# Causal rotary attention followed by a Sinkhorn-routed two-expert feed-forward layer

A Trainium2 kernel in Tile, and a series of changes to it. Each change is traced through the code, then its result is given.

The kernel projects queries, keys and values for each batch. It finds row maxima of the scores in `row_max`, then `attend` forms transposed scores in PSUM, applies `AF.Exp` into `pT` and accumulates values in `ps_ac`. In the unit loop, generators for projection, `finish` and `route` are advanced in small steps between attention steps by two `Lane` objects, and they draw their PSUM tiles from the single-slot `bg` tag. After the unit loop the last half is finished with `alone=True`, and the experts run on gathered rows with weights split into high and low parts. Tile derives the semaphores from tile accesses, and slots of a tag pass from one tile to the next in code order.

## The inputs

The reference program's inputs, by name, type and shape:

~~~text
L0_attn_x: float32 [4, 1024, 256]
L0_attn_Wq_down: float32 [256, 1024]
L0_attn_Wk_down: float32 [256, 1024]
L0_attn_Wv_down: float32 [256, 1024]
L0_attn_Wq_up_c: float32 [64, 8]
L0_attn_Wq_up_e: float32 [64, 8]
L0_attn_Wk_up_c: float32 [64, 8]
L0_attn_Wk_up_e: float32 [64, 8]
L0_attn_Wv_up: float32 [64, 16]
L0_attn_Wc: float32 [256, 256]
L0_ffn_router_w: float32 [8, 256]
L0_ffn_router_b: float32 [8]
L0_ffn_temperature: float32 [1]
L0_ffn_wg: float32 [8, 256, 512]
L0_ffn_wp: float32 [8, 256, 512]
L0_ffn_wo: float32 [8, 512, 256]
~~~

## The kernel

This version passes the check below. Parts that the changes do not touch are left out, as marked.

~~~python
import math
from contextlib import ExitStack
import concourse.bass as bass
import concourse.tile as tile
from concourse import mybir
from concourse.masks import make_identity
from concourse._compat import with_exitstack
F32 = mybir.dt.float32
F32R = mybir.dt.float32r
BF16 = mybir.dt.bfloat16
I32 = mybir.dt.int32
AF = mybir.ActivationFunctionType
ALU = mybir.AluOpType
AX = mybir.AxisListType
N_MX, N_ST, N_BG = (2,2,1)
R_BUFS, X1_BUFS, PT_BUFS, SIDE, SCAT = (1,2,3,0.035,0.07)
EO = 6
SIDE3 = 0.2
BUD3 = ((8,0,8,0),(4,4,8,8))
YB = 2
XG = 2
SCAT3 = 0.4
DZ = 3
HB = 6
SURE = 3
NMX = 1
NDV = 2
HOLE = (0,8)
PR = (200,0,0)
LEAD = 44
PSUM = bass.MemoryType.PSUM
DRAM = bass.MemoryType.DRAM
P = 128
EPS_LN = 1e-5
EPS_GATE = 1e-8
MASKED = -1e30
SINKHORN_ITERS = 3
# ... lines 38 to 54 left out
):
    nc = tc.nc
    B, T, C = x_in.shape
    DH = ups_in.shape[2] // 2
    DHE = DH // 2
    H = C // DH
    E, _, FF = wg_in.shape
    NB = T // P
    CC = C // P
    HG = 4
    NG = H // HG
    QC = 512
    NQC = T // QC
    BPQ = QC // P
    VW = DH + 1
    SLOT = 32
    NROW = 6 * DH
    NFC = FF // P
    scale = 1.0 / math.sqrt(DH)
    BT = B * T
    ER = 512
    SR = 256
    REGION = BT + SR
    NOVER = (2 * BT - 4 * ER + 2 * (SR - 1)) // SR
    NLIST = (E - 1) * REGION + 2 * ER + NOVER * SR
    NLIST += -NLIST % P
    const = ctx.enter_context(tc.tile_pool(name="const", bufs=1))
    sinkp = ctx.enter_context(tc.tile_pool(name="sinkp", bufs=2))
    small = ctx.enter_context(tc.tile_pool(name="small", bufs=4))
    ps_mx = ctx.enter_context(tc.tile_pool(name="ps_mx", bufs=N_MX, space=PSUM))
    ps_st = ctx.enter_context(tc.tile_pool(name="ps_st", bufs=N_ST, space=PSUM))
    ps_bg = ctx.enter_context(tc.tile_pool(name="ps_bg", bufs=N_BG, space=PSUM))
    ps_ac = ctx.enter_context(tc.tile_pool(name="ps_ac", bufs=1, space=PSUM))
    dram = ctx.enter_context(tc.tile_pool(name="dram", bufs=1, space=DRAM))
    work = ctx.enter_context(tc.tile_pool(name="work", bufs=1))
    actx = ctx.enter_context(ExitStack())
    attn = actx.enter_context(tc.tile_pool(name="attn", bufs=1, side="right"))
    exps = actx.enter_context(tc.tile_pool(name="exps", bufs=PT_BUFS, side="right"))
    pctx = ctx.enter_context(ExitStack())
    proj = pctx.enter_context(tc.tile_pool(name="proj", bufs=1))
    def mx_tile(name):
        return ps_mx.tile([P, 2 * QC], F32, tag="mx", name=name)
    def bg_tile(name):
        return ps_bg.tile([P, QC], F32, tag="bg", name=name)
    def st_tile(name):
        return ps_st.tile([P, QC], F32, tag="st", name=name)
    turn, spare = [0], []
    def any_tile(name):
        turn[0] += 1
        if not (turn[0] % 7) % 2:
            if not spare:
                both = mx_tile(name)
                spare.append(both[:, QC:])
                return both[:, :QC]
            return spare.pop()
        return (bg_tile, st_tile, st_tile)[turn[0] % 7 // 2](name)
    nc.scalar.preload_act_table_set("natural_log_exp_and_others")
    NST = 3
    qs = [attn.tile([P, NQC, HG, QC], BF16, name=f"qs{i}") for i in range(NST)]
    ks = [attn.tile([P, NQC, HG, QC], BF16, name=f"ks{i}") for i in range(NST)]
    va = [attn.tile([P, NB, H * VW + SLOT - VW], F32, name=f"va{i}") for i in range(2)]
# ... lines 116 to 118 left out
    ups = small.tile([P, 3, 2 * DH], F32, tag="up", name="ups", bufs=1)
# ... lines 120 to 122 left out
    def load_x(b, half):
        t = proj.tile([P, CC, QC], F32, tag="x_half", name=f"xh{b}_{half}")
        nc.sync.dma_start(
            out=t, in_=x_t[b, :, half * QC : (half + 1) * QC].rearrange("(c p) t -> p c t", p=P)
        )
        x_half[b, half] = t
    load_x(0, 0)
    nc.sync.dma_start(out=down[1], in_=downs[1])
    rope = proj.tile([P, 4, T], F32, name="rope")
# ... lines 132 to 136 left out
    ident = const.tile([P, P], F32, name="ident")
    make_identity(nc, ident)
    mask = const.tile([P, T], BF16, name="mask")
# ... lines 140 to 144 left out
    reach = const.tile([P, P], F32, name="reach")
# ... lines 146 to 149 left out
    neg_half = const.tile([P, BPQ], F32, name="neg_half")
# ... lines 151 to 155 left out
    wqk_h = proj.tile([P, CC, 4 * P], F32R, name="wqk_h")
    wqk_l = proj.tile([P, CC, 4 * P], F32R, name="wqk_l")
    wv_h = proj.tile([P, CC, C], F32R, name="wv_h")
    wv_l = proj.tile([P, CC, C], F32R, name="wv_l")
    wc_sb = const.tile([P, CC, C], F32, name="wc_sb")
    rwT = const.tile([P, CC, E], F32, name="rwT")
    rb_sb = const.tile([P, E], F32, name="rb_sb")
    rtemp = const.tile([P, 1], F32, name="rtemp")
    def split(hi, lo, src, sub=None):
        nc.scalar.copy(hi, src)
        (sub or nc.vector).tensor_tensor(lo, src, hi.bitcast(F32), ALU.subtract)
    def mm3(ps, terms):
        n = len(terms)
        for i, (sh, sl, mh, ml) in enumerate(terms):
            nc.tensor.matmul(ps, lhsT=sh, rhs=mh, start=(i == 0), stop=False)
            nc.tensor.matmul(ps, lhsT=sh, rhs=ml, start=False, stop=False)
            nc.tensor.matmul(ps, lhsT=sl, rhs=mh, start=False, stop=(i == n - 1))
    for n in range(3):
# ... lines 174 to 180 left out
        wT = proj.tile([P, QC], F32, tag="r", name=f"wT{n}", bufs=R_BUFS)
# ... lines 182 to 199 left out
    WAIT = -1.0
    attended = {}
    parts = {}
    def project(b, half, tile_):
        if half == 0:
            parts[b] = dram.tile([2, NQC, 3, DH, H, QC], BF16, name=f"parts{b}", tag="parts", bufs=2)
# ... lines 206 to 210 left out
        hi = proj.tile([P, CC, QC], F32R, tag="xT_h", name=f"xT_h{n}")
        lo = proj.tile([P, CC, QC], F32R, tag="xT_l", name=f"xT_l{n}")
# ... lines 213 to 217 left out
        def chunk(k):
            ps = tile_(f"qk_ps{n}_{k}")
            cut = slice(k * P, (k + 1) * P)
            mm3(ps, [(wqk_h[:, c, cut], wqk_l[:, c, cut], hi[:, c], lo[:, c]) for c in range(CC)])
            return ps
        def store(k, src, sub, rows):
            lv = proj.tile([P, 3, QC], BF16, tag=f"lv{k}", name=f"lv{n}_{k}")
            nc.scalar.copy(lv[:, 0], src)
            r = proj.tile([P, QC], F32, tag="r", name=f"r{n}_{k}", bufs=R_BUFS)
# ... lines 227 to 240 left out
        for o in range(2):
            ps = chunk(o)
            for of, tag, row in ((own, "own", 2 * o), (others, "oth", 3 - 2 * o)):
                t = proj.tile([P, QC], F32, tag=f"{tag}{o}", name=f"{tag}{n}_{o}", bufs=R_BUFS)
# ... lines 245 to 271 left out
    def stack(unit, g):
        b, gs, qcs = unit
        i = units.index(unit) % NST
        def of(tiles, h, half):
            return tiles[i][:, gs.index(g) if qcs == (0,) else half, h]
        return (lambda h, half: of(qs, h, half)), (lambda h, half: of(ks, h, half))
    queued = [None]
    def load_stack(unit, halves=None):
        b, gs, qcs = unit
        i = units.index(unit) % NST
        for gi, g in enumerate(gs):
            heads = slice(g * HG, (g + 1) * HG)
            for c, qk_parts in enumerate(((0, 0), (0, 1), (0, 2), (1, 0), (1, 1), (2, 0))):
                for qk, tiles in enumerate((qs, ks)):
                    wanted = halves or (range(qcs[-1] + 1) if qk else qcs)
                    f0, f1 = wanted[0], wanted[-1] + 1
                    s0 = gi if qcs == (0,) else f0
                    rows = tiles[i][:NROW].rearrange("(d c) f h t -> d c f (h t)", c=6)
                    queued[0] = nc.sync.dma_start(
                        out=rows[:, c, s0 : s0 + f1 - f0],
                        in_=parts[b][qk, f0:f1, qk_parts[qk], :, heads].rearrange("f d h t -> d f (h t)"),
                    )
    def row_max(unit):
        b, gs, qcs = unit
        for g, half in [(g, qc) for g in gs for qc in qcs]:
            q, k = stack(unit, g)
            n = f"{b}_{g}_{half}"
            mx = work.tile([P, HG * BPQ], F32, tag="mx", name=f"mx{n}", bufs=2)
            for h in range(HG):
                for t in range(BPQ):
                    if half or t % 2 == 0:
                        both = mx_tile(f"s{n}_{h}_{t}")
                    at = 0 if half else t % 2 * QC
                    w = half * QC + (t + 1) * P
                    for k0 in range(0, w, QC):
                        m = min(w - k0, QC)
                        nc.tensor.matmul(
                            both[:, at + k0 : at + k0 + m], lhsT=q(h, half)[:NROW, t * P : (t + 1) * P],
                            rhs=k(h, k0 // QC)[:NROW, :m], start=True, stop=True,
                        )
                        if k0 + m == w:
                            dump = work.tile([P, T], BF16, tag="dump", name=f"d{n}_{h}_{t}", bufs=1)
                            nc.vector.tensor_tensor_reduce(
                                out=dump[:, :w], in0=both[:, at : at + w], in1=mask[:, T - w :], scale=1.0,
                                scalar=MASKED, op0=ALU.add, op1=ALU.max,
                                accum_out=mx[:, h * BPQ + t : h * BPQ + t + 1],
                            )
                        yield
            R = HG * BPQ
            tp = bg_tile(f"mxT{n}")
            nc.tensor.transpose(tp[:R, :P], mx, ident)
            nm = work.tile([R, 2, P], BF16, tag="nm", name=f"nm{n}", bufs=2)
            nc.scalar.activation(nm[:, 0], tp[:R, :P], AF.Copy, scale=-1.0)
            nc.vector.scalar_tensor_tensor(nm[:, 1], tp[:R, :P], -1.0, nm[:, 0], ALU.mult, ALU.subtract)
            i = units.index(unit) % NST
            at = gs.index(g) if qcs == (0,) else half
            for j in range(2):
                nc.scalar.dma_start(
                    out=qs[i][NROW + j : NROW + j + 1, at].rearrange("o h t -> o (h t)"), in_=nm[:, j]
                )
            yield 0
# ... lines 333 to 336 left out
    def in_turn(ins):
        if diagonal[0] is not None:
            tc.add_manual_dep(
                ins.ins, diagonal[0].ins.name,
                mybir.DependencyInfo(mybir.DependencyClass.NoSync, mybir.DependencyReason.SCHED_ONLY),
                reason="the attention goes first",
            )
    def attend(unit):
        b, gs, qcs = unit
        for g in gs:
            if qcs == (0,):
                y = late_pool[0].tile([P, QC], F32, name=f"yT{b}_{g}_0")
            else:
                y = work.tile([P, T], F32, tag=f"yT{g}", name=f"yT{b}_{g}", bufs=2 if g == 0 else 1)
# ... lines 351 to 354 left out
        def values(g, qc, kb, lo, pT):
            nkb = (qc + 1) * BPQ
            if kb == 0:
                acc[g, qc] = ps_ac.tile([P, QC], F32, tag="ac", name=f"y{b}_{g}_{qc}")
            for h in (HG - 1, *range(HG - 1)):
                at = (g * HG + h) * VW
                nc.tensor.matmul(
                    acc[g, qc][SLOT * h : SLOT * (h + 1), lo:], lhsT=va[b % 2][:, kb, at : at + SLOT],
                    rhs=pT[:, h, lo:], start=(kb == 0), stop=(kb == nkb - 1),
                )
            if kb == nkb - 1:
                nc.scalar.copy(yT[b, g, qc], acc[g, qc])
        for g, qc in [(g, qc) for g in gs for qc in qcs]:
            q, k = stack(unit, g)
            for kb in range((qc + 1) * BPQ):
                lo = max(0, kb * P - qc * QC)
                n = f"{b}_{g}_{qc}_{kb}"
                pT = exps.tile([P, HG, QC], F32, tag="pT", name=f"pT{n}")
                late = unit in units[len(units) - NMX :]
                w = QC - lo
                m = QC // w if w < 3 * P else 1
                for h in range(HG):
                    two = late and m == 1 and h < 2
                    if two and h == 0:
                        both = mx_tile(f"sT{n}_{h}")
                    if two:
                        st = both[:, h * QC :]
                    elif h % m == 0:
                        st = st_tile(f"sT{n}_{h}")
                    nc.tensor.matmul(
                        st[:, h % m * w : (h % m + 1) * w],
                        lhsT=k(h, kb // BPQ)[: NROW + 2, kb % BPQ * P : (kb % BPQ + 1) * P],
                        rhs=q(h, qc)[: NROW + 2, lo:], start=True, stop=True,
                    )
                    if two and h:
                        nc.scalar.activation(
                            pT[:, :2, lo:], both.rearrange("p (h t) -> p h t", t=QC)[:, :, :w], AF.Exp, scale=scale
                        )
                    elif not two and h % m == m - 1:
                        nc.scalar.activation(
                            pT[:, h + 1 - m : h + 1, lo:], st[:, : m * w].rearrange("p (h t) -> p h t", t=w),
                            AF.Exp, scale=scale,
                        )
                    yield
                if kb >= qc * BPQ:
                    block = pT[:, :, lo : lo + P]
                    if unit in units[len(units) - NDV :]:
                        nc.vector.tensor_tensor(
                            block, block, reach.unsqueeze(1).to_broadcast([P, HG, P]), ALU.min
                        )
                    else:
                        diagonal[0] = nc.gpsimd.affine_select(
                            out=block, in_=block, pattern=[[0, HG], [1, P]], compare_op=ALU.is_ge,
                            fill=0.0, base=0, channel_multiplier=-1,
                        )
                behind.append((g, qc, kb, lo, pT))
                if len(behind) >= PT_BUFS:
                    values(*behind.pop(0))
# ... lines 413 to 416 left out
    pairs = dram.tile([NLIST, 4], I32, name="pairs")
    results = dram.tile([BT + ER, C], F32, name="results")
    x1_rows = dram.tile([BT, C], F32, name="x1_rows")
    rank = const.tile([P, E], F32, name="rank")
    base = const.tile([P, E], F32, name="base")
    floor = const.tile([P, E], F32, name="floor")
    for e in range(E):
        nc.gpsimd.memset(rank[:, e : e + 1], float(E - e))
        nc.gpsimd.memset(base[:, e : e + 1], float(e * REGION))
        nc.gpsimd.memset(floor[:, e : e + 1], float(e * REGION + ER))
    ones = const.tile([P, P], F32, name="ones")
    nc.gpsimd.memset(ones, 1.0)
    ones_b = const.tile([P, P], BF16, name="ones_b")
    nc.gpsimd.memset(ones_b, 1.0)
    before = const.tile([P, P], BF16, name="before")
# ... lines 432 to 436 left out
    slot_i = const.tile([1, NOVER], I32, name="slot_i")
    nc.gpsimd.iota(slot_i, pattern=[[1, NOVER]], base=0, channel_multiplier=0)
    slot_no = const.tile([1, NOVER], F32, name="slot_no")
    nc.gpsimd.tensor_copy(slot_no, slot_i)
    def prepare():
# ... lines 442 to 444 left out
        PER = NLIST // P
        no_pair = exps.tile([P, HG * QC], F32, tag="pT", name="no_pair")
        no_pair = no_pair[:, : 4 * PER].bitcast(I32).rearrange("p (n w) -> p n w", w=4)
        nc.gpsimd.iota(no_pair[:, :, 3], pattern=[[1, PER]], base=0, channel_multiplier=PER)
        nc.vector.tensor_single_scalar(no_pair[:, :, 0], no_pair[:, :, 3], ER - 1, ALU.bitwise_and)
        nc.vector.tensor_single_scalar(no_pair[:, :, 1], no_pair[:, :, 0], BT, ALU.bitwise_or)
        nc.vector.memset(no_pair[:, :, 2:4], 0)
        nc.gpsimd.dma_start(out=pairs.rearrange("(p n) w -> p n w", p=P), in_=no_pair)
        none = exps.tile([P, HG * QC], F32, tag="pT", name="none")[:, :C]
        nc.vector.memset(none, 0.0)
        nc.gpsimd.dma_start(
            out=results[BT:].rearrange("(n p) c -> p n c", p=P),
            in_=none.unsqueeze(1).to_broadcast([P, ER // P, C]),
        )
        nc.sync.dma_start(out=rwT, in_=router_w.rearrange("(c p) e -> p c e", p=P))
        nc.sync.dma_start(out=rb_sb, in_=router_b.partition_broadcast(P))
        nc.sync.dma_start(out=rtemp, in_=temperature.partition_broadcast(P))
        nc.vector.tensor_scalar_max(rtemp, rtemp, 0.1)
# ... lines 463 to 465 left out
    def layernorm(x, n):
        mv = small.tile([P, BPQ, 2], F32, tag="mv", name=f"mv_{n}", bufs=2)
        for i in range(BPQ):
            st = small.tile([P, 6], F32, tag="bnst", name=f"bnst_{n}_{i}")
            nc.vector.bn_stats(st, x[:, i, :])
            nc.vector.bn_aggr(mv[:, i, :], st)
        rstd = small.tile([P, BPQ], F32, tag="rstd", name=f"rstd_{n}", bufs=2)
        nc.gpsimd.tensor_scalar_add(rstd, mv[:, :, 1], EPS_LN)
# ... lines 474 to 479 left out
    def apart(what, kind, ins, others):
        seen = no_deps.setdefault(what, {})
        for o in others:
            for i in seen.get(o, ()):
                tc.declare_no_dep(ins.ins, i, reason="they touch rows of their own")
        seen.setdefault(kind, []).append(ins.ins)
    logits = {}
    def early_pool():
        return tc.tile_pool(name="early", bufs=1, reuse_waits="tile")
    def ffn_pool():
        return tc.tile_pool(name="ffn", bufs=1, side="right", reuse_waits="tile")
    def finish(b, halves=range(NQC), alone=False):
        if b not in logits:
            logits[b] = sinkp.tile([P, NB, E], F32, tag="lg", name=f"lg{b}")
        lg = logits[b]
        for half in halves:
            n = f"{b}_{half}"
            x1 = work.tile([P, BPQ, C], F32, tag="x1", name=f"x1_{n}", bufs=X1_BUFS)
            with tc.issue_after(queued[0].ins):
                nc.sync.dma_start(
                    out=x1, in_=x_in[b, half * QC : (half + 1) * QC].rearrange("(n p) c -> p n c", p=P)
                )
            yns, zTs, pos, xTs, rts = {}, {}, {}, {}, {}
            def own_tile(name):
                turn[0] += 1
                if not alone or turn[0] % 3 == 1:
                    return bg_tile(name)
                if turn[0] % 3 == 0:
                    return ps_ac.tile([P, QC], F32, tag="ac", name=name)
                return mx_tile(name)[:, :QC]
            def f_normal(i):
                tp = (st_tile if alone else bg_tile)(f"yt_ps{n}_{i}")
                for g in range(NG):
                    nc.tensor.transpose(
                        tp[:, g * P : (g + 1) * P], yT[b, g, half][:, i * P : (i + 1) * P], ident
                    )
                yv = tp.rearrange("p (h s) -> p h s", s=SLOT)
                rec = small.tile([P, H], F32, tag="rec", name=f"rec{n}_{i}")
                nc.vector.reciprocal(rec, yv[:, :, DH])
                yn = yns[i] = work.tile([P, H, DH], F32, tag="yn", name=f"yn{n}_{i}", bufs=YB)
                nc.vector.tensor_tensor(
                    yn, yv[:, :, :DH], rec.unsqueeze(2).to_broadcast([P, H, DH]), ALU.mult
                )
            def f_turn(i, src, of, name):
                if i % 2 == 0:
                    of[i // 2] = own_tile(f"{name}_ps{n}_{i}")
                tp = of[i // 2][:, i % 2 * C : (i % 2 + 1) * C]
                for c in range(CC):
                    nc.tensor.transpose(tp[:, c * P : (c + 1) * P], src[:, c * P : (c + 1) * P], ident)
                pool, bufs = (early, BPQ) if alone else (work, YB)
                zT = zTs[i] = pool.tile([P, CC, P], F32, tag="zT", name=f"{name}{n}_{i}", bufs=bufs)
                nc.scalar.copy(zT, tp.rearrange("p (c n) -> p c n", c=CC))
            def f_out(i):
                if i % 2 == 0:
                    pos[i // 2] = own_tile(f"po{n}_{i}")
                po = pos[i // 2][:, i % 2 * C : (i % 2 + 1) * C]
                for c in range(CC):
                    nc.tensor.matmul(
                        po, lhsT=zTs[i][:, c, :], rhs=wc_sb[:, c, :], start=(c == 0), stop=(c == CC - 1)
                    )
                nc.vector.tensor_tensor(x1[:, i, :], x1[:, i, :], po, ALU.add)
            def f_score(i):
                if i % 2 == 0:
                    rts[i // 2] = own_tile(f"rt{n}_{i}")
                rt = rts[i // 2]
                for c in range(CC):
                    nc.tensor.matmul(
                        rt[:, i % 2 * E : (i % 2 + 1) * E], lhsT=zTs[i][:, c, :], rhs=rwT[:, c, :],
                        start=(c == 0), stop=(c == CC - 1),
                    )
                if i % 2:
                    at = half * BPQ + i - 1
                    nc.vector.tensor_tensor(
                        lg[:, at : at + 2], rt[:, : 2 * E].rearrange("p (n e) -> p n e", e=E),
                        rb_sb.unsqueeze(1).to_broadcast([P, 2, E]), ALU.add,
                    )
            wide = BPQ if alone else 2
            for i0 in range(0, BPQ, wide):
                for i in range(i0, i0 + wide):
# ... lines 559 to 567 left out
            r0 = b * T + half * QC
            store = nc.sync if alone else nc.gpsimd
            ins = store.dma_start(
                out=x1_rows[r0 : r0 + QC].rearrange("(n p) c -> p n c", p=P), in_=x1
# ... lines 572 to 579 left out
            for i0 in range(0, BPQ, wide):
# ... lines 581 to 583 left out
                for i in range(i0, i0 + wide):
                    f_score(i)
                    yield 0.3
            dst = lg[:, half * BPQ : (half + 1) * BPQ, :]
            nc.vector.tensor_scalar(dst, dst, rtemp, None, ALU.mult)
            yield 0.1
    def per_block(ap):
        return ap.unsqueeze(2).to_broadcast([P, NB, E])
    def per_expert(ap):
        return ap.unsqueeze(1).to_broadcast([P, NB, E])
    def route(b):
        lg = logits[b]
        def tiny(name):
            return sinkp.tile([P, NB], F32, tag=name, name=f"{name}{b}")
        def wide(name):
            return sinkp.tile([P, NB, E], F32, tag=name, name=f"{name}{b}")
        for it in range(SINKHORN_ITERS):
            m = tiny("sk_m")
            nc.vector.tensor_reduce(m, lg, AX.X, ALU.max)
            yield 0.0
            nc.vector.tensor_tensor(lg, lg, per_block(m), ALU.subtract)
            yield 0.0
            ex = wide("sk_ex")
            nc.scalar.activation(ex, lg, AF.Exp)
            yield 0.0
            s = tiny("sk_s")
# ... lines 610 to 613 left out
            yield 0.0
            nc.vector.tensor_tensor(lg, lg, per_block(ls), ALU.subtract)
            yield 0.0
            pm = sinkp.tile([P, E], F32, tag="sk_pm", name=f"sk_pm{b}_{it}")
            nc.vector.tensor_reduce(pm, lg.rearrange("p n e -> p e n"), AX.X, ALU.max)
            yield 0.0
            tp = bg_tile(f"sk_tp{b}_{it}")
# ... lines 621 to 626 left out
            es = sinkp.tile([P, E], F32, tag="sk_es", name=f"sk_es{b}_{it}")
# ... lines 628 to 630 left out
            nm = sinkp.tile([E, 1], F32, tag="sk_nm", name=f"sk_nm{b}_{it}")
            nc.vector.tensor_reduce(nm, tp[:E, :P], AX.X, ALU.max, negate=True)
            yield 0.0
            wt = sinkp.tile([E, P], F32, tag="sk_wt", name=f"sk_wt{b}_{it}")
            nc.scalar.activation(wt, tp[:E, :P], AF.Exp, bias=nm)
            dm = sinkp.tile([E, E], F32, tag="sk_dm", name=f"sk_dm{b}_{it}")
            nc.vector.tensor_scalar(dm, ident[:E, :E], nm, None, ALU.mult)
            yield 0.0
            ws = sinkp.tile([E, P], F32, tag="sk_ws", name=f"sk_ws{b}_{it}")
            ct = sinkp.tile([E, 1], F32, tag="sk_ct", name=f"sk_ct{b}_{it}")
# ... lines 641 to 645 left out
            cl = sinkp.tile([E, 1], F32, tag="sk_cl", name=f"sk_cl{b}_{it}")
            nc.scalar.activation(cl, ct, AF.Ln)
            yield 0.0
            dg = sinkp.tile([E, E], F32, tag="sk_dg", name=f"sk_dg{b}_{it}")
# ... lines 650 to 696 left out
        ent = sinkp.tile([P, NB, 2, 4], I32, tag="ent", name=f"ent{b}")
# ... lines 698 to 707 left out
        both = sinkp.tile([P, NB, E], BF16, tag="so_m", name=f"so_m{b}")
        nc.vector.tensor_tensor(both, picks[0], picks[1], ALU.add)
        yield 0.0
        sums = sinkp.tile([P, E], F32, tag="so_s", name=f"so_s{b}")
        nc.vector.tensor_reduce(sums, both.rearrange("p n e -> p e n"), AX.X, ALU.add)
        mf = both.rearrange("p n e -> p (n e)")
        NE = NB * E
# ... lines 715 to 730 left out
        at = sinkp.tile([P, 2, NB], F32, tag="so_a", name=f"so_a{b}")
# ... lines 732 to 737 left out
        ati = sinkp.tile([P, 2, NB], I32, tag="so_i", name=f"so_i{b}")
# ... lines 739 to 752 left out
    def tab(name, shape):
        return small.tile([1, *shape], F32, tag=name, name=name, bufs=1)
# ... lines 755 to 758 left out
    def lay_out():
# ... lines 760 to 762 left out
        needi = small.tile([1, E], I32, tag="needi", name="needi", bufs=1)
# ... lines 764 to 792 left out
        tables["slots"] = small.tile([1, 2, NOVER], I32, tag="ti", name="ti", bufs=1)
        nc.vector.tensor_copy(tables["slots"], table)
        tables["filled"] = small.tile([1, 1], I32, name="filled", bufs=1)
        nc.vector.tensor_copy(tables["filled"], upto[:, E - 1 :])
        yield 0.0
    def value(r, s, top):
        return nc.values_load(
            tables["slots"][0:1, r, s : s + 1], engines=[mybir.EngineType.SP], min_val=0, max_val=top,
            skip_runtime_bounds_check_because="worked out on the chip from counts that add up to 2 * B * T",
        )
    added = []
    def after(ins, other):
        tc.add_manual_dep(
            ins.ins, other.ins.name,
            mybir.DependencyInfo(mybir.DependencyClass.Sync, mybir.DependencyReason.DATA),
            reason="rows that both may touch",
        )
    class Slot:
        def __init__(self, which, s):
            self.which, self.s, self.name = which, s, f"{which}_{s}"
            self.rows = SR if which == 2 else ER
            self.blocks = self.rows // P
            self.raw, self.hl = [None] * 3, [None] * 3
            self.like = None
    lists = {}
    def pairs_of(k):
        if k.which == 2:
            row = value(1, k.s, NLIST - SR)
            k.ent = const.tile([P, k.blocks, 4], I32, name=f"ent_{k.name}")
# ... lines 822 to 825 left out
        if k.which not in lists:
            ent = lists[k.which] = const.tile([P, E, k.blocks, 4], I32, name=f"ents{k.which}")
# ... lines 828 to 835 left out
    def gather(k):
        k.xg = early.tile([P, ER // P, C], F32, tag="xg", name=f"xg{k.name}", bufs=XG)
        for j in range(k.blocks):
            ins = nc.gpsimd.indirect_dma_start(
                out=k.xg[:, j], out_offset=None, in_=x1_rows[: BT if k.which else BT - T],
                in_offset=bass.IndirectOffsetOnAxis(ap=k.ent[:, j, 0:1], axis=0),
            )
            if not k.which:
                in_turn(ins)
                apart("x1", "early", ins, ("last",))
    def weights(k, i):
        if k.like is not None:
            return
        if k.which == 2:
            if i == 0:
                k.e = value(0, k.s, E - 1)
            rows_e = bass.ds(k.e, 1)
        else:
            rows_e = slice(k.s, k.s + 1)
        w, n, f = ((wg_in, CC, FF), (wp_in, CC, FF), (wo_in, NFC, C))[i]
        t = k.raw[i] = early.tile([P, n, f], F32, tag=f"w{i}", name=f"w{i}_{k.name}")
        nc.sync.dma_start(out=t, in_=w[rows_e].rearrange("e (k p) f -> p (e k) f", p=P))
    def halves(k, i):
        if k.like is not None:
            k.hl[i] = k.like.hl[i]
            return
        w = k.raw[i]
        hi = ffn.tile(list(w.shape), F32R, tag=f"wh{i}", name=f"wh{i}_{k.name}", bufs=2)
        lo = ffn.tile(list(w.shape), F32R, tag=f"wl{i}", name=f"wl{i}_{k.name}", bufs=2)
        for n in range(w.shape[1] * w.shape[2] // QC):
            split(*(t.rearrange("p k f -> p (k f)")[:, n * QC : (n + 1) * QC] for t in (hi, lo, w)))
        k.hl[i] = hi, lo
    def rows(k, tile_):
        k.xh = early.tile([P, CC, ER], F32R, tag="xh", name=f"xh{k.name}", bufs=2)
        k.xl = early.tile([P, CC, ER], F32R, tag="xl", name=f"xl{k.name}", bufs=2)
        for c in range(CC):
            tp = tile_(f"xgT_ps{k.name}_{c}")
            for j in range(k.blocks):
                nc.tensor.transpose(tp[:, j * P : (j + 1) * P], k.xg[:, j, c * P : (c + 1) * P], ident)
            split(k.xh[:, c, : k.rows], k.xl[:, c, : k.rows], tp[:, : k.rows])
    def slot(k, between):
        R = k.rows
        hs = []
        for f in range(NFC):
# ... lines 880 to 884 left out
            r = early.tile([P, ER], F32, tag="relu", name=f"relu{k.name}_{f}", bufs=3)[:, :R]
            nc.scalar.activation(r, gate, AF.Relu)
            nc.vector.tensor_tensor(r, r, lin, ALU.mult)
            hh, hlo = (
                ffn.tile([P, ER], F32R, tag=i, name=f"{i}{k.name}_{f}", bufs=HB)[:, :R] for i in ("hh", "hl")
# ... lines 890 to 895 left out
        for j in range(k.blocks):
            cut = slice(j * P, (j + 1) * P)
            if j % 2 == 0:
                both = st_tile(f"eo{k.name}_{j}")
            po = both[:, j % 2 * C : (j % 2 + 1) * C]
            mm3(po, [(hs[f][0][:, cut], hs[f][1][:, cut], h_[:, f], l_[:, f]) for f in range(NFC)])
            eo = early.tile([P, C], F32, tag="eo", name=f"eo{k.name}_{j}", bufs=EO)
            nc.scalar.activation(eo, po, AF.Copy, scale=k.ent[:, j, 2:3].bitcast(F32))
            ins = nc.gpsimd.indirect_dma_start(
                out=results[:, :], out_offset=bass.IndirectOffsetOnAxis(ap=k.ent[:, j, 1:2], axis=0),
                in_=eo, in_offset=None, compute_op=ALU.add,
            )
            apart(f"results{k.name}", "add", ins, ("add",))
            if not k.which:
                apart("results", "early", ins, ("last",))
            for o in added:
# ... lines 912 to 917 left out
    def drain(gen):
        for _ in gen:
            pass
    class Lane:
        def __init__(self):
            self.todo, self.spent, self.budget = [], 0.0, 0.0
        def add(self, name, gen):
            self.todo.append((name, gen))
        def one(self):
            while self.todo:
                try:
                    c = next(self.todo[0][1])
                    return 0.0 if c is None else c
                except StopIteration:
                    self.todo.pop(0)
            return None
        def give(self, budget):
            self.budget += budget
            while self.todo and self.spent < self.budget:
                c = self.one()
                if c is None or c == WAIT:
                    self.spent = self.budget
                    break
                self.spent += max(c, 0.05)
            if not self.todo:
                self.spent = self.budget
        def until(self, name):
            while any(n == name for n, _ in self.todo):
                if self.one() is None:
                    break
    drain(project(0, 0, any_tile))
    load_stack(units[0], (0,))
    drain(project(0, 1, any_tile))
    load_stack(units[0], (1,))
    load_stack(units[1])
    maxima = (1 if step is None else step for u in units for step in row_max(u))
    spare.clear()
    early = project(1, 0, bg_tile)
    attended_to = maxed = 0
    for n in range(HG * BPQ + 1):
        maxed += next(maxima)
        if n % 3 == 2:
            next(early, None)
    lane, side = Lane(), Lane()
    lane.add("P1", early)
    lane.add("P1", project(1, 1, bg_tile))
    lane.add("prepare", prepare())
    budget = {0: (8.0, 8.0, 8.0, 11.3), 1: (9.5, 9.5, 6.0, 11.3), 2: (9.5, 9.5, 6.0, 0.0)}
    first = [Slot(0, e) for e in range(E)]
    second = [Slot(1, e) for e in reversed(range(E))]
    second[0].like = first[-1]
    further = [Slot(2, n) for n in range(NOVER)]
    early = None
    def begin_early():
        pairs_of(first[0])
        for i in range(3):
            weights(first[0], i)
        gather(first[0])
    routed = [0]
    for i, unit in enumerate(units):
# ... lines 978 to 980 left out
        if g == 0 and qcs[0] == 0 and b > 0:
            if b == 1:
                lane.until("P2h0")
            elif b == 2:
                lane.until("P3h0")
            lane.add(f"F{b - 1}", finish(b - 1))
            if b + 1 < B:
                lane.add(f"P{b + 1}", project(b + 1, 1, bg_tile))
            if last:
                lane.until(f"P{b}")
                pctx.close()
                late_pool[0] = pctx.enter_context(tc.tile_pool(name="late", bufs=1, reuse_waits="tile"))
        if g == 1 and 0 < b < B - 1 or g == 0 and last and qcs[0] == 1:
            lane.until(f"F{b - 1}")
        if g == 0 and last and qcs[0] == 1:
            lane.add("F", finish(b, (0,)))
        if g == 3 and b + 2 < B:
            lane.add(f"P{b + 2}h0", project(b + 2, 0, bg_tile))
        steps = len(gs) * sum(HG * BPQ * (qc + 1) for qc in qcs)
        give = BUD3[qcs[0]][g] if last else budget[b][g]
        for n, over in enumerate(attend(unit)):
            attended_to += not over
            if i + 2 < len(units):
                if units[i + 2][0] != units[i + 1][0]:
                    if n == 30:
                        lane.until(f"P{b + 1}")
                        load_stack(units[i + 2])
                elif n == 4:
                    load_stack(units[i + 2])
            while maxed < min(attended_to + LEAD, HG * BPQ + 3 * attended_to):
                with tc.high_priority(offset=PR[0]):
                    step = next(maxima, None)
# ... lines 1013 to 1015 left out
            with tc.high_priority(offset=PR[1]):
                lane.give(give / steps)
            if routed[0] < b and not any(m == f"F{b - 1}" for m, _ in lane.todo):
                routed[0] = b
                side.add("R", route(b - 1))
            at = n - HG * BPQ * (len(qcs) - 1)
            hole[0] = qcs[-1] > 0 and HOLE[0] <= at < HOLE[1]
            with tc.high_priority(offset=PR[2]):
                side.give(SIDE3 if last else SIDE)
            if last and routed[0] == b and not side.todo and early is None:
                early = pctx.enter_context(early_pool())
                begin_early()
# ... lines 1028 to 1032 left out
    if early is None:
        early = pctx.enter_context(early_pool())
        begin_early()
    rows(first[0], st_tile)
    actx.close()
    experts = ctx.enter_context(ExitStack())
    ffn = experts.enter_context(ffn_pool())
    for gen in (finish(B - 1, (1,), alone=True), route(B - 1), lay_out()):
        drain(gen)
    filled = nc.values_load(
# ... lines 1043 to 1045 left out
    def begin(keys, n, given):
        if n == len(keys):
            return
        k, nxt = keys[n], keys[n + 1] if n + 1 < len(keys) else None
        early_next = nxt is not None and (nxt.which == 0 or k.which > 0)
        if n not in given and (k.which and (n == 0 or not keys[n - 1].which)):
            pairs_of(k)
            gather(k)
        if early_next:
            pairs_of(nxt)
            gather(nxt)
        if n not in given:
            if n == 0:
                for i in range(3):
                    weights(k, i)
            rows(k, st_tile)
        for i in range(3):
            halves(k, i)
            if nxt is not None:
                weights(nxt, i)
            yield
    def run(keys, given=()):
        drain(begin(keys, 0, given))
        for n, key in enumerate(keys):
            slot(key, begin(keys, n + 1, given))
    run(first + second + further[:SURE], (0,))
    experts.close()
    pctx.close()
    with tc.If(filled > SURE):
        added.clear()
        with early_pool() as early, ffn_pool() as ffn:
            run(further[SURE:])
    zp = ctx.enter_context(tc.tile_pool(name="zp", bufs=1))
    y_rows = out.rearrange("b t c -> (b t) c")
    zs = {}
    def rows_of(of, i, cut=slice(0, BPQ)):
        return of[i * QC : (i + 1) * QC].rearrange("(p n) c -> p n c", p=P)[:, cut]
    def load_z(i):
        z = zp.tile([P, CC, FF], F32, tag="z", name=f"z{i}", bufs=BT // QC)
        z = zs[i] = z.rearrange("p k f -> p (k f)").rearrange("p (n c) -> p n c", c=C)
        nc.sync.dma_start(out=z, in_=rows_of(results, i))
    def store_z(i, z, cut=slice(0, BPQ)):
        nc.sync.dma_start(out=rows_of(y_rows, i, cut), in_=z[:, cut])
# ... lines 1089 to 1092 left out
    for i in range(n_z):
        z = zs.pop(i)
        mv = small.tile([P, BPQ, 2], F32, tag="mv", name=f"mv_f{i}", bufs=2)
        for j in range(BPQ):
            st = small.tile([P, 6], F32, tag="bnst", name=f"bnst_f{i}_{j}")
            nc.vector.bn_stats(st, z[:, j, :])
            nc.vector.bn_aggr(mv[:, j, :], st)
        rstd = small.tile([P, BPQ], F32, tag="rstdz", name=f"rstd_f{i}", bufs=4)
        nc.gpsimd.tensor_scalar_add(rstd, mv[:, :, 1], EPS_LN / 4)
        nc.gpsimd.tensor_tensor(rstd, rstd, neg_half, ALU.pow)
        off = small.tile([P, BPQ], F32, tag="offz", name=f"off_f{i}", bufs=4)
# ... lines 1104 to 1120 left out
_OUTS = [((4, 1024, 256), 'float32')]
def _rope_tables(t, dim, heads):
    import numpy as np
    inv_freq = np.float32(1.0) / np.float32(10000.0) ** (np.arange(0, dim, 2, dtype=np.float32) / np.float32(dim))
    freqs = np.arange(t, dtype=np.float32)[:, None] * inv_freq.astype(np.float32)[None, :]
    emb = np.concatenate((freqs, freqs), axis=-1)
    cos, sin = np.cos(emb).astype(np.float32).T, np.sin(emb).astype(np.float32).T
    tables = (cos[0::2], -sin[0::2], cos[1::2], sin[1::2])
    return np.stack([np.tile(np.repeat(a, heads, axis=0), (2, 1)) for a in tables])
# ... lines 1130 to 1136 left out
    def parts(s):
        e = a[f'W{s}_up_e']
        return np.concatenate([a[f'W{s}_up_c'], e[:, 0::2], e[:, 1::2]], axis=1)
# ... lines 1140 to 1159 left out
def kernel(**inputs):
# ... lines 1161 to 1167 left out
    for name, a in _laid_out(inputs).items():
        arrays[f"in_{name}_dram"] = a
        args.append(nc.dram_tensor(f"in_{name}_dram", a.shape, _mybir.dt.from_np(a.dtype), kind="ExternalInput").ap())
    for i, (shape, dtype) in enumerate(_OUTS):
        dt = _mybir.dt.from_np(_np.dtype(dtype))
        args.append(nc.dram_tensor(f"out_{i}_dram", shape, dt, kind="ExternalOutput").ap())
# ... lines 1174 to 1179 left out
~~~

## The check

Each version is built for the chip and then run in the instruction-level simulator with its race detector on. The run must end, and the outputs must be finite and agree with the reference within bounds. A version can fail by a data race (a PSUM bank conflict among them), a semaphore race, a deadlock, NaN or inf, wrong values, a read of memory that it has not written, or a refusal by the build. The simulator fills memory that was never written with NaN and refuses most reads of bytes that still belong to an earlier tile. Tile gives a tile its slot at its first write; tiles of one tag take their slots in the order in which the code first writes them, while other ready work may be reordered; a deadlock over slots is found when the kernel is built.

## Change 1, to the kernel above

~~~diff
--- before.py
+++ after.py
@@ -374,23 +374,17 @@
                 w = QC - lo
                 m = QC // w if w < 3 * P else 1
                 for h in range(HG):
-                    two = late and m == 1 and h < 2
-                    if two and h == 0:
-                        both = mx_tile(f"sT{n}_{h}")
-                    if two:
-                        st = both[:, h * QC :]
-                    elif h % m == 0:
-                        st = st_tile(f"sT{n}_{h}")
+                    if h % m == 0:
+                        if late and h // m % 2:
+                            st = mx_tile(f"sT{n}_{h}")[:, :QC]
+                        else:
+                            st = st_tile(f"sT{n}_{h}")
                     nc.tensor.matmul(
                         st[:, h % m * w : (h % m + 1) * w],
                         lhsT=k(h, kb // BPQ)[: NROW + 2, kb % BPQ * P : (kb % BPQ + 1) * P],
                         rhs=q(h, qc)[: NROW + 2, lo:], start=True, stop=True,
                     )
-                    if two and h:
-                        nc.scalar.activation(
-                            pT[:, :2, lo:], both.rearrange("p (h t) -> p h t", t=QC)[:, :, :w], AF.Exp, scale=scale
-                        )
-                    elif not two and h % m == m - 1:
+                    if h % m == m - 1:
                         nc.scalar.activation(
                             pT[:, h + 1 - m : h + 1, lo:], st[:, : m * w].rearrange("p (h t) -> p h t", t=w),
                             AF.Exp, scale=scale,
~~~

In the last unit, the paired two-head `mx` score tile and its joint exponential give way to one tile per score group, taken alternately from `st_tile` and `mx_tile`. Two things are to be checked: whether the added `mx` tiles and those of `row_max` can always get slots in order, and whether the `AF.Exp` calls cover all `HG` heads of `pT` from written columns only.

`late` selects the last `NMX` = 1 unit, and `ps_mx` has `N_MX` = 2 slots. `w` is 512, 384, 256 or 128, so `m` is 1, 1, 2 or 4. With `m` = 1, heads 1 and 3 take an `mx` tile whose matmul and `AF.Exp` both precede the `yield`. With `m` = 2, only heads 2 and 3 share one, open across one `yield`; with `m` = 4 the sole group is on `st`. `row_max` requests a new `both` only after the last reduction of the previous one, so it keeps at most one open at a `yield`. Lane and side work draws on `bg_tile`. In code order at most 1 + 1 = 2 `mx` tiles are open, so the earliest waiting tile always finds a slot.

Each matmul writes `st[:, h % m * w : (h % m + 1) * w]`. At `h % m == m - 1` the group's `m` matmuls have filled columns 0 to `m * w`, which is what `st[:, : m * w]` reads. That gives 4, 2 or 1 exponentials of 1, 2 or 4 heads: all `HG` = 4 heads of `pT`, from written columns.

Verdict: it passes the check.

Result: the version passed the check.

## Change 2, to the kernel above

~~~diff
--- before.py
+++ after.py
@@ -539,19 +539,12 @@
                     )
                 nc.vector.tensor_tensor(x1[:, i, :], x1[:, i, :], po, ALU.add)
             def f_score(i):
-                if i % 2 == 0:
-                    rts[i // 2] = own_tile(f"rt{n}_{i}")
-                rt = rts[i // 2]
+                if not rts:
+                    rts[0] = own_tile(f"rt{n}")
                 for c in range(CC):
                     nc.tensor.matmul(
-                        rt[:, i % 2 * E : (i % 2 + 1) * E], lhsT=zTs[i][:, c, :], rhs=rwT[:, c, :],
+                        rts[0][:, i * E : (i + 1) * E], lhsT=zTs[i][:, c, :], rhs=rwT[:, c, :],
                         start=(c == 0), stop=(c == CC - 1),
-                    )
-                if i % 2:
-                    at = half * BPQ + i - 1
-                    nc.vector.tensor_tensor(
-                        lg[:, at : at + 2], rt[:, : 2 * E].rearrange("p (n e) -> p n e", e=E),
-                        rb_sb.unsqueeze(1).to_broadcast([P, 2, E]), ALU.add,
                     )
             wide = BPQ if alone else 2
             for i0 in range(0, BPQ, wide):
~~~

`f_score` now gathers the router scores of all blocks of a half in one `own_tile`, and its addition of `rb_sb` into `lg` is removed. Two things are to be checked: whether `lg` is written with scores plus bias before the `rtemp` multiply reads it, and whether `rts[0]` can keep the single `bg` slot while the later `f_turn` calls obtain their tiles.

Each odd `i` used to write `lg[:, at : at + 2]` from `rt` plus `rb_sb`. The diff deletes that write and adds no other, while `nc.vector.tensor_scalar(dst, dst, rtemp, None, ALU.mult)` still reads `dst`. This is a fault of its own, but it needs a run to show; slots are settled earlier, when the kernel is built.

`N_BG` is 1, and with `alone` false `own_tile` always returns `bg_tile`. `rts[0]` takes that slot at the first matmul of `f_score(0)` and holds it until `f_score(3)` has written columns `3 * E` to `4 * E`.

`f_score(2)` reads `zTs[2]`, which `f_turn` at `i` = 2 copies out of a fresh `own_tile`, also `bg`. The copy needs one of `YB` = 2 `zT` slots, freed only when `f_score(0)` or `f_score(1)` has read its operand, so `rts[0]` already holds the bank. The transposes for `i` = 2 wait for `bg`; `bg` waits for `f_score(2)` and `f_score(3)`; `f_score(2)` waits for `zTs[2]`; `zTs[2]` waits for those transposes. One slot is asked to hold two open tiles, and the circle is closed.

Verdict: it deadlocks.

Result: the version deadlocked.

~~~text
DeadlockException: Deadlock detected!
Tile ent2_7625 (needed by I-7626, InstMemset from kernel.py::691) is waiting for a slot of tag 'ent' of pool 'sinkp' (bufs=2); all of that tag's slots are held by ent0_3968, ent1_6088.
Tile lg2_6580 (needed by I-6938, InstTensorScalarPtr from kernel.py::581) is waiting for a slot of tag 'lg' of pool 'sinkp' (bufs=2); all of that tag's slots are held by lg0_2426, lg1_4512.
Tile xh3_1_4005 (needed by I-4006, InstDMACopy from kernel.py::125) is waiting for a slot of tag 'x_half' of pool 'proj' (bufs=1); all of that tag's slots are held by xh3_0_3042.
Tile xT_h3_0_3999 (needed by I-4001, InstTensorCopy from kernel.py::165) is waiting for a slot of tag 'xT_h' of pool 'proj' (bufs=1); all of that tag's slots are held by xT_h2_1_3021.
[cut]
~~~

## Change 3, on top of change 1

~~~diff
--- before.py
+++ after.py
@@ -533,19 +533,12 @@
                     )
                 nc.vector.tensor_tensor(x1[:, i, :], x1[:, i, :], po, ALU.add)
             def f_score(i):
-                if i % 2 == 0:
-                    rts[i // 2] = own_tile(f"rt{n}_{i}")
-                rt = rts[i // 2]
+                if not rts:
+                    rts[0] = own_tile(f"rt{n}")
                 for c in range(CC):
                     nc.tensor.matmul(
-                        rt[:, i % 2 * E : (i % 2 + 1) * E], lhsT=zTs[i][:, c, :], rhs=rwT[:, c, :],
+                        rts[0][:, i * E : (i + 1) * E], lhsT=zTs[i][:, c, :], rhs=rwT[:, c, :],
                         start=(c == 0), stop=(c == CC - 1),
-                    )
-                if i % 2:
-                    at = half * BPQ + i - 1
-                    nc.vector.tensor_tensor(
-                        lg[:, at : at + 2], rt[:, : 2 * E].rearrange("p (n e) -> p n e", e=E),
-                        rb_sb.unsqueeze(1).to_broadcast([P, 2, E]), ALU.add,
                     )
             wide = BPQ if alone else 2
             for i0 in range(0, BPQ, wide):
~~~

`f_score` now collects all blocks' router scores of a half in one `own_tile`, and the `tensor_tensor` that added `rb_sb` into `lg` is deleted. Two things are to be checked: whether the single `bg` slot can serve `f_turn` while `rts[0]` still awaits later blocks, and whether every row of `lg` holds biased scores before it is scaled by `rtemp` and read by `route`.

`N_BG` is 1, and for a half with `alone` false `own_tile` returns `bg_tile` on every call. `rts[0]` is created in `f_score(0)` and takes the slot at its first matmul. Its later writers are `f_score(1)`, `f_score(2)` and `f_score(3)`, so it is released only after the fourth block. `f_turn` requests another `own_tile` at every even `i`, and the one for `i` = 2 must supply `zTs[2]`. With `YB` = 2 slots for `zT`, that copy cannot land until `f_score(0)` or `f_score(1)` has consumed its operand, by which time `rts[0]` owns `bg`.

The circle has four links. The transposes for `i` = 2 need the `bg` slot; the slot needs `f_score(2)` and `f_score(3)` to finish with `rts[0]`; `f_score(2)` needs `zTs[2]`; `zTs[2]` is copied from those transposes. Two open tiles face one slot.

For `lg`, the deleted `tensor_tensor` wrote `lg[:, at : at + 2]`, and the diff supplies no replacement ahead of the `rtemp` multiply that reads `dst`. That second fault would appear in a run; the slot circle is met first, during the build.

Verdict: it deadlocks.

Result: the version deadlocked.

~~~text
DeadlockException: Deadlock detected!
Tile ent2_7625 (needed by I-7626, InstMemset from kernel.py::685) is waiting for a slot of tag 'ent' of pool 'sinkp' (bufs=2); all of that tag's slots are held by ent0_3968, ent1_6088.
Tile lg2_6580 (needed by I-6938, InstTensorScalarPtr from kernel.py::575) is waiting for a slot of tag 'lg' of pool 'sinkp' (bufs=2); all of that tag's slots are held by lg0_2426, lg1_4512.
Tile xh3_1_4005 (needed by I-4006, InstDMACopy from kernel.py::125) is waiting for a slot of tag 'x_half' of pool 'proj' (bufs=1); all of that tag's slots are held by xh3_0_3042.
Tile xT_h3_0_3999 (needed by I-4001, InstTensorCopy from kernel.py::165) is waiting for a slot of tag 'xT_h' of pool 'proj' (bufs=1); all of that tag's slots are held by xT_h2_1_3021.
[cut]
~~~
